# A change to a kernel

A Trainium2 kernel in raw Bass. Each change is traced through the code before it is run; then its result is given, and at the end why.

## The inputs

From the reference program:

~~~python
kernel_name = 'mk_decoder_postln_d2_seqx_r4_0cd960'
~~~

The reference program's inputs, by name, type and shape:

~~~text
x: float32 [8, 256, 512]
ctx_2048: float32 [8, 256, 512]
mask_Bx1x2048_fk1: float32 [8, 1, 512]
L0_attn_q_out: float32 [512, 512]
L0_attn_k_out: float32 [512, 512]
L0_attn_v_out: float32 [512, 512]
L0_attn_w_out: float32 [512, 512]
L0_xattn_Wq: float32 [256, 256]
L0_xattn_bq: float32 [256]
L0_xattn_Wk: float32 [256, 256]
L0_xattn_bk: float32 [256]
L0_xattn_Wv: float32 [256, 256]
L0_xattn_bv: float32 [256]
L0_ffn_W_router: float32 [512, 8]
L0_ffn_W_gate: float32 [512, 1376]
L0_ffn_W_up: float32 [512, 1376]
L0_ffn_W_down: float32 [1376, 512]
L0_ffn_sA_gate: float32 [512, 8]
L0_ffn_sB_gate: float32 [8, 1376]
L0_ffn_sA_up: float32 [512, 8]
L0_ffn_sB_up: float32 [8, 1376]
L0_ffn_sA_down: float32 [1376, 8]
L0_ffn_sB_down: float32 [8, 512]
L0_ffn_A_gate: float32 [8, 512, 8]
L0_ffn_B_gate: float32 [8, 8, 1376]
L0_ffn_A_up: float32 [8, 512, 8]
L0_ffn_B_up: float32 [8, 8, 1376]
L0_ffn_A_down: float32 [8, 1376, 8]
L0_ffn_B_down: float32 [8, 8, 512]
L0_ffn_expert_bias: float32 [8]
L1_attn_W_dq: float32 [512, 128]
L1_attn_W_uq: float32 [128, 512]
L1_attn_q_ln_g: float32 [128]
L1_attn_q_ln_b: float32 [128]
L1_attn_W_dkv: float32 [512, 128]
L1_attn_W_ukv: float32 [128, 1024]
L1_attn_kv_ln_g: float32 [128]
L1_attn_kv_ln_b: float32 [128]
L1_attn_W_o: float32 [512, 512]
L1_xattn_Wq: float32 [512, 2048]
L1_xattn_Wk: float32 [512, 512]
L1_xattn_Wv: float32 [512, 512]
L1_xattn_Wo: float32 [2048, 512]
L1_xattn_q_norm_w: float32 [128]
L1_xattn_k_norm_w: float32 [128]
L1_ffn_router_w: float32 [512, 8]
L1_ffn_gate_w: float32 [8, 512, 512]
L1_ffn_up_w: float32 [8, 512, 512]
L1_ffn_down_w: float32 [8, 512, 512]
L1_ffn_shared_gate_w: float32 [512, 512]
L1_ffn_shared_up_w: float32 [512, 512]
L1_ffn_shared_down_w: float32 [512, 512]
~~~

## The kernel

This version passes the check below. Parts that the changes do not touch are left out, as marked.

~~~python
from contextlib import ExitStack
import concourse.bass as bass
from concourse import mybir
F32 = mybir.dt.float32
BF16 = mybir.dt.bfloat16
F32R = mybir.dt.float32r
ALU = mybir.AluOpType
ACT = mybir.ActivationFunctionType
AX = mybir.AxisListType
P = 128
B = 8
T = 256
D = 512
KC = D // P
TT = T // P
TURNS = B // 2
H = 16
DH = D // H
# ... lines 19 to 21 left out
    def __init__(self, base, turn, turns, first=0):
        self.base, self.per, self.at, self.first = base, [0] * 8, {}, first
        for use, bank in turn:
            self.at[use] = (bank, self.per[bank])
            self.per[bank] += 1
        self.after = [n + turns * per for n, per in zip(base, self.per)]
    def bank(self, use):
        return self.at[use][0]
    def before(self, use, turn):
        bank, nth = self.at[use]
        return turn * self.per[bank] + (self.base[bank] + nth - self.first * self.per[bank])
class Segments:
# ... lines 34 to 37 left out
        self.after, self.now = self.last.after, self.loop
    def bank(self, use):
        return self.now.bank(use)
    def before(self, use, turn):
        return self.now.before(use, turn)
    def walk(self, engine, front, sequence):
# ... lines 44 to 46 left out
        with engine.Fori(0, TURNS - 1) as turn:
            sequence(turn, 0, (turn, 1, turn))
            sequence(turn, 1, (turn, 0, turn + 1))
        self.now = self.last
        sequence(TURNS - 1, 0, (TURNS - 1, 1, TURNS - 1))
        sequence(TURNS - 1, 1, None)
# ... lines 53 to 58 stand in the diff
    pairs = [(0, 0), (0, 1), (1, 0)]
    for k, (a, b) in enumerate(pairs):
        ins = pe.matmul(out, stationary[a].bitcast(F32R), moving[b].bitcast(F32R), start=start and k == 0,
                        stop=stop and k == len(pairs) - 1, **more)
    return ins
class Core:
    def __init__(self, nc, ctx):
        self.nc, self.ctx = nc, ctx
        self.banks = ctx.enter_context(nc.psum_tensor("banks", [P, 8, 512], F32))
        self.psum = [self.banks[:, i, :] for i in range(8)]
        self.bank_full = [ctx.enter_context(nc.semaphore(f"bank_full{i}")) for i in range(8)]
        self.bank_free = [ctx.enter_context(nc.semaphore(f"bank_free{i}")) for i in range(8)]
        self.uses = [0] * 8
        self.held, self.held_ctx = [], ctx.enter_context(ExitStack())
        self.ident = ctx.enter_context(nc.sbuf_tensor("ident", [P, P], F32))
        self.ident_bf = ctx.enter_context(nc.sbuf_tensor("ident_bf", [P, P], BF16))
        self.causal = ctx.enter_context(nc.sbuf_tensor("causal", [P, 4, P], BF16))
        self.minus_half = ctx.enter_context(nc.sbuf_tensor("minus_half", [P, 32], F32))
    def semaphore(self, name):
        self.held.append(self.held_ctx.enter_context(self.nc.semaphore(name)))
# ... lines 79 to 87 left out
def constants(core):
    nc = core.nc
    with ExitStack() as ctx:
# ... lines 91 to 93 left out
        def _(pool):
            for bank in range(8):
                pool.sem_inc(core.bank_free[bank], 1)
            pool.memset(core.ident[:, :], 0.0).then_inc(filled, 1)
            pool.memset(core.ident_bf[:, :], 0.0).then_inc(filled, 1)
            pool.memset(core.causal[:, :, :], 0.0).then_inc(filled, 1)
            pool.memset(core.minus_half[:, :], -0.5).then_inc(filled, 1)
            pool.wait_ge(filled, 4)
            pool.affine_select(out=core.ident[:, :], in_=core.ident[:, :], compare_op=ALU.not_equal, fill=1.0,
                               base=0, pattern=[[-1, P]], channel_multiplier=1).then_inc(filled, 1)
            pool.affine_select(out=core.ident_bf[:, :], in_=core.ident_bf[:, :], compare_op=ALU.not_equal,
# ... lines 105 to 109 left out
class Norm:
    def __init__(self, core, name):
# ... lines 112 to 118 left out
        self.loaded = [core.semaphore(f"{name}_x_loaded{u}") for u in range(2)]
# ... lines 120 to 124 left out
def norm_dve(core, norm, uses, turn, u):
    dve = core.nc.vector
    full, free = core.bank_full, core.bank_free
# ... lines 128 to 132 left out
    dve.wait_ge(norm.loaded[u], turn * 16 + 16)
# ... lines 134 to 151 left out
    for j in range(TT):
        dve.wait_ge(norm.rstd_ready, turn * 2 + (u + 1))
        dve.tensor_scalar(z[:, j, :], z[:, j, :], norm.moments[:, j, 0:1], norm.rstd[:, j:j + 1],
                          ALU.subtract, ALU.mult).then_inc(norm.out_ready, 1)
def norm_pool(core, norm, turn, u, steps=Norm.STEPS):
# ... lines 157 to 160 left out
def load_x(core, norm, x_src, b, u):
    core.nc.sync.dma_start(norm.x[:, u], x_src[b].rearrange("(j p) d -> p j d", p=P)).then_inc(norm.loaded[u], 16)
# ... lines 163 to 165 left out
def rows_in_and_out(core, norm, uses, x_src, x_dst, load_context=None, context_free=None):
    sp = core.nc.sync
    def x_free(turn, u):
        bank, n = uses.bank(f"y1.{u}"), uses.before(f"y1.{u}", turn)
# ... lines 170 to 181 left out
            load_x(core, norm, x_src, turn * 2 + (u + 2), u)
            store_x(core, norm, x_dst, turn * 2 + u, turn, u)
    for u in range(2):
# ... lines 185 to 193 stand in the diff
    def front_uses(u):
# ... lines 195 to 213 stand in the diff
    full, free, psum = core.bank_full, core.bank_free, core.psum
    with ExitStack() as ctx:
        core.ctx_stage = ctx
        def sb(tag, shape, dtype=F32):
            return ctx.enter_context(nc.sbuf_tensor(f"{name}_{tag}", shape, dtype))
        def sem(tag):
            return core.semaphore(f"{name}_{tag}")
        norm = Norm(core, name)
        if latent:
# ... lines 223 to 231 left out
            low = sb("low", [P, 4, RANK])
            lowT = sb("lowT", [P, 4, P])
            low_steps = sem("low_steps")
            low_rstd_ready = sem("low_rstd_ready")
        else:
            w_q = sb("w_q", [P, KC, D])
            w_k = sb("w_k", [P, KC, D])
            w_v = sb("w_v", [P, KC, D])
            x_high = sb("x_high", [P, KC, T])
            x_rest = sb("x_rest", [P, KC, T])
            x_steps = sem("x_steps")
# ... lines 243 to 277 stand in the diff
        def wait_full(engine, use, turn):
            engine.wait_ge(full[uses.bank(use)], uses.before(use, turn) + 1)
        def wait_free(engine, use, turn):
# ... lines 281 to 287 stand in the diff
            rows_in_and_out(core, norm, uses, x_src, x_dst)
        @block.gpsimd
        def _(pool):
            if latent:
                pool.dma_start(w_down[:, :, 0:RANK], weights["dq"].rearrange("(c p) n -> p c n", p=P)).then_inc(weights_loaded, 16)
                pool.dma_start(w_down[:, :, RANK:], weights["dkv"].rearrange("(c p) n -> p c n", p=P)).then_inc(weights_loaded, 16)
                pool.dma_start(w_uq[:, :], weights["uq"]).then_inc(weights_loaded, 16)
                pool.dma_start(w_ukv[:, :], weights["ukv"]).then_inc(weights_loaded, 16)
                for j, key in enumerate(("q_g", "kv_g")):
# ... lines 297 to 303 stand in the diff
            def front(turn, u, own):
                if latent:
# ... lines 306 to 319 stand in the diff
                    use = f"xT{j}.{u}"
                    wait_full(act, use, turn)
                    act.copy(xT[:, 2 * j:2 * j + 2, :], psum[uses.bank(use)][:, :].rearrange("p (c t) -> p c t", c=2))\
                        .then_inc(free[uses.bank(use)], 1)
            def take_lowT(turn, u, own):
                use = f"lowT.{u}"
                wait_full(act, use, turn)
                act.wait_ge(weights_loaded, 16 * SMALL)
                for j in range(2):
                    ins = act.activation(lowT[:, 2 * j:2 * j + 2, :],
                                         psum[uses.bank(use)][:, 2 * j * P:(2 * j + 2) * P].rearrange("p (c t) -> p c t", c=2),
                                         ACT.Identity, bias=beta[:, j:j + 1], scale=gamma[:, j:j + 1])
                ins.then_inc(free[uses.bank(use)], 1)
            def front(turn, u, own):
                take_xT(turn, u, own)
                if latent:
                    take_lowT(turn, u, own)
            def sequence(turn, u, following):
                b = turn * 2 + u
                for j in range(2):
                    use = f"q{j}.{u}"
                    wait_full(act, use, turn)
                    act.activation(qT[:, 2 * j:2 * j + 2, :], psum[uses.bank(use)][:, :].rearrange("p (c t) -> p c t", c=2),
                                   ACT.Copy, scale=float(DH) ** -0.5).then_inc(free[uses.bank(use)], 1)
                for j in range(TT):
# ... lines 345 to 374 stand in the diff
                    take_lowT(*following)
            uses.walk(act, front, sequence)
        @block.vector
        def _(dve):
            for key in whole_w:
                dve.wait_ge(loaded[key], 16)
                high_part(dve, high_w[key][:, :, :], whole_w[key][:, :, :]).then_inc(rounded, 1)
                if key in ("q", "k"):
                    split_weight(dve, key)
            def front(turn, u, own):
                b = own * 2 + u
                if not latent:
                    for j in range(2):
                        wait_free(dve, f"xT{j}.{u}", turn)
                    high_part(dve, x_high[:, :, :], xT[:, :, :]).then_inc(x_steps, 1)
                    dve.wait_ge(x_steps, b * 2 + 1)
                    subtract(dve, x_rest[:, :, :], xT[:, :, :], x_high[:, :, :]).then_inc(x_steps, 1)
                    return
                use = f"low.{u}"
# ... lines 394 to 408 left out
                for part in range(4):
                    j, t = part // 2, part % 2
                    ins = dve.tensor_scalar(low[:, part, :], bank[:, (2 * t + j) * P:(2 * t + j + 1) * P],
                                            low_moments[:, part, 0:1], low_rstd[:, part:part + 1],
                                            ALU.subtract, ALU.mult)
# ... lines 414 to 477 stand in the diff
            uses.walk(dve, front, sequence)
        @block.tensor
        def _(pe):
            if latent:
                pe.wait_ge(weights_loaded, 16 * SMALL)
            def done(ins, use):
                ins.then_inc(full[uses.bank(use)], 1)
            def wait_split(key):
                pe.wait_ge(*split_of(key))
            def transpose_x(turn, u, own):
                pe.wait_ge(norm.loaded[u], own * 16 + 16)
                for j in range(2):
                    use = f"xT{j}.{u}"
                    wait_bank(pe, use, turn)
                    for c in range(2):
                        for t in range(TT):
                            d = 2 * j + c
                            ins = pe.transpose(psum[uses.bank(use)][:, (c * TT + t) * P:(c * TT + t + 1) * P],
                                               norm.x[:, u, t, d * P:(d + 1) * P], core.ident[:, :])
                    done(ins, use)
            def low_product(turn, u, own):
                for j in range(2):
                    wait_free(pe, f"xT{j}.{u}", turn)
                use = f"low.{u}"
# ... lines 502 to 506 left out
                done(ins, use)
            def transpose_low(turn, u, own):
                use = f"low.{u}"
                wait_free(pe, use, turn)
                use = f"lowT.{u}"
                wait_bank(pe, use, turn)
                for part in range(4):
                    ins = pe.transpose(psum[uses.bank(use)][:, part * P:(part + 1) * P], low[:, part, :], core.ident[:, :])
                done(ins, use)
            def front(turn, u, own):
                transpose_x(turn, u, own)
                if latent:
                    low_product(turn, u, own)
                    transpose_low(turn, u, own)
            def sequence(turn, u, following):
                b = turn * 2 + u
                if latent:
                    wait_bank(pe, f"v1.{u}", turn)
                else:
                    pe.wait_ge(x_steps, b * 2 + 2)
                for key in ("q", "k"):
                    for j in range(2):
                        use = f"{key}{j}.{u}"
                        wait_bank(pe, use, turn)
                        for m in range(2):
                            cols = slice((2 * j + m) * P, (2 * j + m + 1) * P)
                            out = psum[uses.bank(use)][:, m * T:(m + 1) * T]
                            if latent:
                                w, low_x = (w_uq, lowT[:, 0:2, :]) if key == "q" else (w_ukv, lowT[:, 2:4, :])
# ... lines 536 to 543 left out
                        done(ins, use)
                for t in range(TT):
                    use = f"v{t}.{u}"
                    wait_bank(pe, use, turn)
                    if latent:
                        ins = pe.matmul(psum[uses.bank(use)][:, :], lowT[:, 2 + t, :], w_ukv[:, D:2 * D], start=True, stop=True)
                    else:
                        wait_split("v")
                        for c in range(KC):
# ... lines 553 to 610 stand in the diff
                    low_product(*following)
# ... lines 612 to 630 stand in the diff
                if latent and following:
                    transpose_low(*following)
            uses.walk(pe, front, sequence)
SIZE = T
CH = SIZE // H
POS = D
PT = POS // P
# ... lines 638 to 658 left out
def xattn_schedule(has_next, only_lead=False):
    steps = []
    def add(step):
        primed = step[0].endswith("'") or step[0].startswith("project")
        if has_next if primed else not only_lead:
            steps.append(step)
# ... lines 665 to 670 left out
        for kind, at in (("maxima", MAXIMA_AT), ("shift", SHIFT_AT)):
# ... lines 672 to 690 left out
def cross_attention_masked(core, name, x_src, ctx_src, x_dst, mask, mask_cols, onehot, weights):
# ... lines 692 to 712 left out
    before = BankUses(core.uses, listed("a", first_steps, ring), 1)
    looped = BankUses(before.after, listed("0", middle, ring) + listed("1", middle, ring), TURNS - 1)
    ending = BankUses(looped.after, listed("0", middle, ring) + listed("1", last, ring), 1)
    core.uses = ending.after
    full, free, psum = core.bank_full, core.bank_free, core.psum
    with ExitStack() as ctx:
        core.ctx_stage = ctx
        def sb(tag, shape, dtype=F32):
            return ctx.enter_context(nc.sbuf_tensor(f"{name}_{tag}", shape, dtype))
        def sem(tag):
            return core.semaphore(f"{name}_{tag}")
        norm = Norm(core, name)
        context = sb("context", [P, 2, TT, POS])
# ... lines 726 to 731 left out
        w_q = sb("w_q", [P, TT, SIZE])
        w_k = sb("w_k", [P, TT, SIZE])
        w_v = sb("w_v", [P, TT, SIZE])
# ... lines 735 to 743 left out
        minus_max = sb("minus_max", [P, 2, 4, PT])
# ... lines 745 to 747 left out
        probs = sb("probs", [P, 8, POS])
        heads_out = sb("heads_out", [P, 2, POS])
        inverse = sb("inverse", [P, POS])
# ... lines 751 to 772 left out
        class At:
            def __init__(self, uses, tag, turn, b, u):
                self.uses, self.tag, self.turn, self.b, self.u = uses, tag, turn, b, u
            def bank(self, use):
                return self.uses.bank(self.tag + use)
            def wait_bank(self, engine, use):
                engine.wait_ge(free[self.bank(use)], self.uses.before(self.tag + use, self.turn) + 1)
            def wait_full(self, engine, use):
                engine.wait_ge(full[self.bank(use)], self.uses.before(self.tag + use, self.turn) + 1)
            def wait_free(self, engine, use):
                engine.wait_ge(free[self.bank(use)], self.uses.before(self.tag + use, self.turn) + 2)
# ... lines 784 to 795 left out
        def _(sp):
# ... lines 797 to 801 left out
            def load(b, u):
                sp.dma_start(context[:, u], ctx_src[b].rearrange("(j p) d -> p j d", p=P)).then_inc(context_loaded[u], 16)
                sp.dma_start(target_mask[:, u, :], mask[b].unsqueeze(0).broadcast_to([P, POS])).then_inc(context_loaded[u], 16)
# ... lines 805 to 808 left out
            def stack(w, b, u):
# ... lines 810 to 818 left out
                sp.dma_start(stacked[w][u][MASK_ROW:MAX_ROW],
                             mask_dram[w, b].unsqueeze(1).broadcast_to([len(PAIRS), H, POS])).then_inc(stacked_ready[w][u], 16)
# ... lines 821 to 856 left out
        def _(act):
# ... lines 858 to 864 left out
            def run(steps, at, b, u):
                for kind, n in steps:
                    if kind == "exp":
                        if n >= 8:
                            c, s = divmod((n - 8) // 4, PT)
                            if s == PT - 1:
                                at.wait_full(act, f"context{c}")
# ... lines 872 to 876 left out
                    if kind in ("shift", "shift'"):
# ... lines 878 to 880 left out
                        act.copy(max_rows[:, n % 2, :], psum[7].bitcast(BF16)[0:PARTS * 4, 0:POS]).then_inc(free[7], 1)
# ... lines 882 to 885 left out
                    if kind in ("project q", "project k") and n in (1, 3):
# ... lines 887 to 891 left out
                        act.copy(parts[:, w, part], (whole, rest)[part][:, :, :]).then_inc(part_ready[part], 1)
                    if kind == "project v":
                        at.wait_free(act, "project v0")
# ... lines 895 to 899 left out
                    if kind == "context" and n % 4 == 3:
                        c = n // 4
                        at.wait_full(act, f"context{c}")
                        act.copy(heads_out[:, c % 2, :], psum[6]).then_inc(free[6], 1)
            every_sequence(act, run)
        @block.vector
        def _(dve):
            dve.wait_ge(masks_loaded, 16)
            dve.tensor_scalar(mask_rest[:, 0, 0], mask_rows[:, :], NEG / SCALE, None, ALU.mult).then_inc(mask_split, 1)
            dve.tensor_scalar(mask_rest[:, 1, 0], mask_rows[:, :], 1.0, None, ALU.subtract).then_inc(mask_split, 1)
# ... lines 910 to 917 left out
            def run(steps, at, b, u):
                nb = b + 1
                for kind, n in steps:
# ... lines 921 to 925 left out
                    if kind in ("maxima", "maxima'"):
# ... lines 927 to 932 left out
                        dve.tensor_tensor(max_rest[:, :, :], by_tile, max_parts[:, :, 0, :], ALU.subtract).then_inc(max_steps, 1)
# ... lines 934 to 936 left out
                        dve.tensor_tensor(max_parts[:, :, 2, :], max_rest[:, :, :], max_parts[:, :, 1, :], ALU.subtract).then_inc(max_steps, 1)
# ... lines 938 to 1082 left out
E = 8
# ... lines 1084 to 1087 left out
NLP = 96
# ... lines 1089 to 1109 left out
def feed_forward_lora(core, name, x_src, x_dst, weights):
# ... lines 1111 to 1120 left out
    uses = BankUses(core.uses, turn_uses, TURNS)
    core.uses = uses.after
    full, free, psum = core.bank_full, core.bank_free, core.psum
    with ExitStack() as ctx:
        core.ctx_stage = ctx
        def sb(tag, shape, dtype=F32):
            return ctx.enter_context(nc.sbuf_tensor(f"{name}_{tag}", shape, dtype))
        def sem(tag):
            return core.semaphore(f"{name}_{tag}")
# ... lines 1130 to 1138 left out
        bias = sb("bias", [P, E])
# ... lines 1140 to 1148 left out
        scores = sb("scores", [P, TT, E])
# ... lines 1150 to 1155 left out
        low = sb("low", [P, TT, 2, NLP])
        lowT = sb("lowT", [NLP, 2, T])
# ... lines 1158 to 1176 left out
        def wait_bank(engine, use, turn):
            engine.wait_ge(free[uses.bank(use)], uses.before(use, turn) + 1)
        def wait_full(engine, use, turn):
            engine.wait_ge(full[uses.bank(use)], uses.before(use, turn) + 1)
        def wait_free(engine, use, turn):
            engine.wait_ge(free[uses.bank(use)], uses.before(use, turn) + 2)
        def columns(k):
            return slice(k * PART, min((k + 1) * PART, F0))
        def width(j):
# ... lines 1186 to 1324 left out
        def _(pe):
            pe.wait_ge(first_loaded, 32)
            with pe.Fori(0, TURNS) as turn:
                for u in range(2):
                    def done(ins, use):
                        ins.then_inc(full[uses.bank(use)], 1)
# ... lines 1331 to 1349 left out
                    def dense(j):
# ... lines 1351 to 1358 left out
                        for g, (high, rest) in enumerate(((w_gate, gate_rest), (w_up, up_rest))):
                            for c in range(KC):
                                split_matmul(pe, psum[uses.bank(use)][0:m, g * T:(g + 1) * T], (high[:, c, cols], rest[:, c, cols]),
                                             (x_high[:, c, :], x_rest[:, c, :]), start=g == 0 and c == 0, stop=False,
                                             skip_group_check=True)
# ... lines 1364 to 1396 left out
                    for t in range(TT):
# ... lines 1398 to 1411 left out
                        ins = pe.matmul(psum[uses.bank(use)][:, :], hAT[:, t * P:(t + 1) * P], b_down[:, :], start=False, stop=True,
                                        skip_group_check=True)
                        done(ins, use)
HD = 128
G = 4
HG = H // G
S1 = 256
QUEUE = 3
def cross_attention_grouped(core, name, x_src, ctxT_src, x_dst, weights):
# ... lines 1421 to 1436 left out
    uses = BankUses(core.uses, turn_uses, TURNS)
    core.uses = uses.after
    full, free, psum = core.bank_full, core.bank_free, core.psum
    with ExitStack() as ctx:
        core.ctx_stage = ctx
        def sb(tag, shape, dtype=F32):
            return ctx.enter_context(nc.sbuf_tensor(f"{name}_{tag}", shape, dtype))
        def sem(tag):
            return core.semaphore(f"{name}_{tag}")
        norm = Norm(core, name)
        w_q = sb("w_q", [P, KC, H * HD])
        w_k = sb("w_k", [P, KC, G * HD])
        w_v = sb("w_v", [P, KC, G * HD])
        w_o = sb("w_o", [P, H, D])
        gains = sb("gains", [P, 2])
        gain = sb("gain", [P, 1])
        context = sb("context", [P, 2, KC, S1])
# ... lines 1454 to 1459 left out
        qT = sb("qT", [P, 2, HG, T])
        k_rows = sb("k_rows", [P, TT, G * HD])
        kT = sb("kT", [P, G, S1])
        v = sb("v", [P, TT, G * HD])
        row_max = sb("row_max", [P, H, TT])
        minus_max = sb("minus_max", [P, H, TT])
        probs = sb("probs", [P, QUEUE, TT, S1])
        probsT = sb("probsT", [P, QUEUE, TT, T])
        sums = sb("sums", [P, H, TT])
        inverse = sb("inverse", [P, H, TT])
        inverse_rows = sb("inverse_rows", [P, QUEUE, TT, P])
        spread = sb("spread", [P, 2, T])
        ctxT = sb("ctxT", [P, H, T])
# ... lines 1473 to 1482 left out
        max_ready = sem("max_ready")
        inverted = sem("inverted")
        inverse_spread = sem("inverse_spread")
        def wait_bank(engine, use, turn):
            engine.wait_ge(free[uses.bank(use)], uses.before(use, turn) + 1)
        def wait_full(engine, use, turn):
            engine.wait_ge(full[uses.bank(use)], uses.before(use, turn) + 1)
        def wait_free(engine, use, turn):
            engine.wait_ge(free[uses.bank(use)], uses.before(use, turn) + 2)
# ... lines 1492 to 1509 left out
        def _(act):
# ... lines 1511 to 1519 left out
            with act.Fori(0, TURNS) as turn:
                for u in range(2):
# ... lines 1522 to 1558 left out
                    for s in range(H + 2):
                        if s < H:
# ... lines 1561 to 1564 left out
                            for t in range(TT):
                                ins = act.activation(probs[:, s % QUEUE, t, :], psum[uses.bank(use)][:, t * S1:(t + 1) * S1], ACT.Exp,
                                                     bias=minus_max[:, s, t:t + 1], scale=rroot[:, s // HG, s % HG, t:t + 1],
                                                     accum_out=sums[:, s, t:t + 1])
# ... lines 1569 to 1652 left out
        def _(pe):
            with pe.Fori(0, TURNS) as turn:
                for u in range(2):
                    b = turn * 2 + u
                    def done(ins, use):
                        ins.then_inc(full[uses.bank(use)], 1)
                    def rows(use, left, w, cols):
# ... lines 1660 to 1769 left out
NS = NT + E - 1
ROUTER = 96
AT_ONCE = 4
BUFFERS = 3
# ... lines 1774 to 1781 left out
def mixture(core, name, x_src, x_dst, slot_x, slot_y, weights):
    nc, psum = core.nc, core.psum
    XT, GATE, UP, DOWN = 0, 2, 4, 6
    LAST = NT + NS - 1
    with ExitStack() as ctx:
        def sb(tag, shape, dtype=F32):
            return ctx.enter_context(nc.sbuf_tensor(f"{name}_{tag}", shape, dtype))
        def sem(tag):
            return core.semaphore(f"{name}_{tag}")
        rows = sb("rows", [P, NT + NS, D])
# ... lines 1792 to 1801 left out
        before = sb("before", [P, P], BF16)
# ... lines 1803 to 1815 left out
        index = sb("index", [P, NT], mybir.dt.uint32)
# ... lines 1817 to 1868 left out
        def _(sp):
# ... lines 1870 to 1877 left out
            done = []
            for e in range(E):
# ... lines 1880 to 1882 left out
                if e == BUFFERS:
                    done = [sp.value_load(expert_end[0:1, k:k + 1], min_val=NT, max_val=NT + NS) for k in range(E - BUFFERS)]
# ... lines 1885 to 1973 left out
        def _(dve):
# ... lines 1975 to 2071 left out
            def normalise(k):
                for t in range(k * GROUP, (k + 1) * GROUP):
                    if t == k * GROUP:
                        dve.wait_ge(rstd_ready, k + 1)
                    dve.tensor_scalar(rows[:, t, :], rows[:, t, :], moments[:, t, 0:1], rstd[:, t:t + 1],
                                      ALU.subtract, ALU.mult).then_inc(out_ready, 1)
# ... lines 2078 to 2188 left out
        core = Core(nc, ctx)
# ... lines 2190 to 2224 left out
        for key, name in names.items():
            laid[f"{short}_{key}"] = i[prefix + name]
    for key, value in ffn0_layout(i).items():
# ... lines 2228 to 2240 left out
~~~

## The check

Each version is built for the chip and then run in the instruction-level simulator with its race detector on. The run must end, and the outputs must be finite and agree with the reference within bounds. A version can fail by a data race, a semaphore race, a deadlock, NaN or inf, wrong values, a read of memory that it has not written, or a refusal by the build. The simulator fills memory that was never written with NaN and refuses most reads of bytes that still belong to an earlier tile.

## Change 1, to the kernel above

~~~diff
--- before.py
+++ after.py
@@ -53,6 +53,8 @@
         self.now = self.loop
 def high_part(engine, out, x):
     return engine.tensor_copy(out.bitcast(F32R), x)
+def high_part_act(act, out, x):
+    return act.copy(out.bitcast(F32R), x)
 def subtract(engine, out, x, part):
     return engine.tensor_tensor(out.bitcast(F32R), x, part, ALU.subtract)
 def split_matmul(pe, out, stationary, moving, start, stop, **more):
@@ -185,9 +187,11 @@
         store_x(core, norm, x_dst, 2 * (TURNS - 1) + u, TURNS - 1, u)
     for u in range(2):
         sp.wait_ge(norm.stored[u], 16 * TURNS + 1)
-UNITS = 12
+PAIRS_OF_HEADS = H // 2
 LAG = 3
-FRONT_AT = UNITS + 1
+FRONT_AT = PAIRS_OF_HEADS + 1
+RING = 4
+SPAN = 3 * P
 RANK = D // 4
 def self_attention(core, name, x_src, x_dst, weights, latent):
     nc = core.nc
@@ -195,19 +199,19 @@
         xT = [(f"xT0.{u}", 0), (f"xT1.{u}", 1)]
         return (xT, [(f"low.{u}", 2)], [(f"lowT.{u}", 3)]) if latent else (xT, [], [])
     def sequence_uses(u, following):
-        out = [(f"q0.{u}", 6), (f"q1.{u}", 7), (f"k0.{u}", 0), (f"k1.{u}", 1), (f"v0.{u}", 2), (f"v1.{u}", 3)]
+        out = [(f"q0.{u}", 0), (f"q1.{u}", 1), (f"k0.{u}", 2), (f"k1.{u}", 3), (f"v0.{u}", 6), (f"v1.{u}", 7)]
         xT, low, lowT = front_uses(1 - u) if following else ([], [], [])
-        for n in range(UNITS + LAG + 1):
-            if n < UNITS:
-                out.append((f"S{n}.{u}", n % 4))
-            if LAG <= n < UNITS + LAG:
-                out.append((f"T{n - LAG}.{u}", 4 + n % 2))
+        for n in range(PAIRS_OF_HEADS + LAG + 1):
+            if n < PAIRS_OF_HEADS:
+                out += [(f"S{n}_{i}.{u}", 2 * (n % 2) + i) for i in range(2)]
+            if LAG <= n < PAIRS_OF_HEADS + LAG:
+                out.append((f"T{n - LAG}.{u}", 4))
             m = n - LAG - 1
-            if m >= 0 and m % 3 == 2:
-                out += [(f"R{m // 3}.{u}", 7), (f"O{m // 3}.{u}", 6)]
+            if m >= 0 and m % 2 == 1:
+                out.append((f"O{m // 2}.{u}", 6 + m // 2 % 2))
             if n == FRONT_AT:
                 out += xT
-        return out + low + [(f"y0.{u}", 4), (f"y1.{u}", 5)] + lowT
+        return out + low + [(f"y0.{u}", 6), (f"y1.{u}", 7)] + lowT
     uses = Segments(core.uses, [use for group in front_uses(0) for use in group],
                     sequence_uses(0, True) + sequence_uses(1, True), sequence_uses(0, True) + sequence_uses(1, False))
     core.uses = uses.after
@@ -243,35 +247,30 @@
         w_o = sb("w_o", [P, KC, D])
         xT = sb("xT", [P, KC, T])
         qT = sb("qT", [P, 4, T])
-        k_of_head = sb("k_of_head", [P, H, T])
+        kT = sb("kT", [P, 4, T])
         v = sb("v", [P, TT, D])
-        minus_max = sb("minus_max", [P, UNITS, 4])
-        sums = sb("sums", [P, 4, 8])
-        inverse = sb("inverse", [P, 4, 8])
-        inverse_rows = sb("inverse_rows", [P, 2, 8, DH])
-        probs = sb("probs", [P, 3, 512])
-        probsT = sb("probsT", [P, 2, 4, 3 * P])
-        spread = sb("spread", [P, 2, T])
-        ctxT = sb("ctxT", [P, 4, T])
-        if not latent:
-            ctx_high = sb("ctx_high", [P, 4, T])
-            ctx_rest = sb("ctx_rest", [P, 4, T])
-            ctx_steps = sem("ctx_steps")
-        whole_w = {} if latent else {"q": w_q, "k": w_k, "v": w_v, "o": w_o}
+        minus_max = sb("minus_max", [P, PAIRS_OF_HEADS, 2, TT])
+        sums = sb("sums", [P, PAIRS_OF_HEADS, 2, TT])
+        inverse = sb("inverse", [P, PAIRS_OF_HEADS, 2, TT])
+        probs = sb("probs", [P, RING, 2, SPAN])
+        probsT = sb("probsT", [P, 2, 4, SPAN])
+        ctx_high = sb("ctx_high", [P, 4, T])
+        ctx_rest = sb("ctx_rest", [P, 4, T])
+        ctx_rounded = sem("ctx_rounded")
+        whole_w = {"o": w_o} if latent else {"q": w_q, "k": w_k, "v": w_v, "o": w_o}
         high_w = {key: sb(f"w_{key}_high", [P, KC, D]) for key in whole_w}
         rest_w = {key: sb(f"w_{key}_rest", [P, KC, D]) for key in whole_w}
-        loaded = {key: sem(f"w_{key}_loaded") for key in {**whole_w, "o": w_o}}
-        if not latent:
-            rounded = sem("w_rounded")
-            split_by = [sem("w_split_by_dve"), sem("w_split_by_pool")]
+        loaded = {key: sem(f"w_{key}_loaded") for key in whole_w}
+        rounded = sem("w_rounded")
+        split_by = {"dve": sem("w_split_by_dve"), "pool": sem("w_split_by_pool")}
+        order_of_split = {"o": ("pool", 1)} if latent else {"q": ("dve", 1), "k": ("dve", 2), "v": ("pool", 1), "o": ("pool", 2)}
         def split_of(key):
-            n = "qkvo".index(key)
-            return split_by[n // 2], n % 2 + 1
+            engine, n = order_of_split[key]
+            return split_by[engine], n
         weights_loaded = sem("weights_loaded")
-        k_cleared = sem("k_cleared")
         max_ready = sem("max_ready")
         inverse_ready = sem("inverse_ready")
-        inverse_spread = sem("inverse_spread")
+        normalised = sem("normalised")
         SMALL = 8
         def wait_bank(engine, use, turn):
             engine.wait_ge(free[uses.bank(use)], uses.before(use, turn) + 1)
@@ -281,7 +280,7 @@
             engine.wait_ge(free[uses.bank(use)], uses.before(use, turn) + 2)
         block = ctx.enter_context(nc.Block())
         def split_weight(engine, key):
-            engine.wait_ge(rounded, "qkvo".index(key) + 1)
+            engine.wait_ge(rounded, list(whole_w).index(key) + 1)
             subtract(engine, rest_w[key][:, :, :], whole_w[key][:, :, :], high_w[key][:, :, :]).then_inc(split_of(key)[0], 1)
         @block.sync
         def _(sp):
@@ -297,7 +296,6 @@
                     pool.dma_start(gamma[:, j:j + 1], weights[key].rearrange("(p a) -> p a", a=1)).then_inc(weights_loaded, 16)
                 for j, key in enumerate(("q_b", "kv_b")):
                     pool.dma_start(beta[:, j:j + 1], weights[key].rearrange("(p a) -> p a", a=1)).then_inc(weights_loaded, 16)
-            pool.memset(k_of_head[:, :, :], 0.0).then_inc(k_cleared, 1)
             for key in ("v", "o"):
                 if key in whole_w:
                     split_weight(pool, key)
@@ -306,14 +304,27 @@
                     pool.wait_ge(low_steps, (own * 2 + u) * 4 + 4)
                     pool.tensor_tensor(low_rstd[:, :], low_vareps[:, :], core.minus_half[:, 0:4], ALU.pow)\
                         .then_inc(low_rstd_ready, 1)
+            def normalise(b, p):
+                pool.wait_ge(inverse_ready, b * PAIRS_OF_HEADS + (p + 1))
+                pool.tensor_tensor(probs[:, p % RING, 0, 0:P], probs[:, p % RING, 0, 0:P],
+                                   inverse[:, p, 0, 0:1].broadcast_to([P, P]), ALU.mult)
+                for i in range(2):
+                    if i == 1:
+                        pool.tensor_scalar(probs[:, p % RING, i, 0:P], probs[:, p % RING, i, 0:P],
+                                           inverse[:, p, i, 0:1], None, ALU.mult)
+                    ins = pool.tensor_scalar(probs[:, p % RING, i, P:SPAN], probs[:, p % RING, i, P:SPAN],
+                                             inverse[:, p, i, 1:2], None, ALU.mult)
+                ins.then_inc(normalised, 1)
             def sequence(turn, u, following):
+                for p in range(PAIRS_OF_HEADS):
+                    normalise(turn * 2 + u, p)
                 if following:
                     front(*following)
                 norm_pool(core, norm, turn, u)
             uses.walk(pool, front, sequence)
         @block.scalar
         def _(act):
-            for key, w in {**whole_w, "o": w_o}.items():
+            for key, w in whole_w.items():
                 act.dma_start(w[:, :, :], weights[key].rearrange("(c p) n -> p c n", p=P)).then_inc(loaded[key], 16)
             def take_xT(turn, u, own):
                 for j in range(2):
@@ -345,30 +356,28 @@
                     use = f"v{j}.{u}"
                     wait_full(act, use, turn)
                     act.copy(v[:, j, :], psum[uses.bank(use)][:, :]).then_inc(free[uses.bank(use)], 1)
-                def exps(n):
-                    use, c, k = f"S{n}.{u}", n // 3, n % 3
-                    act.wait_ge(max_ready, b * UNITS + (n + 1))
-                    if n >= 3:
-                        wait_full(act, f"T{n - 3}.{u}", turn)
-                    heads, width = (4, P) if k == 0 else (2, T)
-                    for i in range(heads):
-                        at = i if k == 0 else 4 + 2 * (k - 1) + i
-                        ins = act.activation(probs[:, n % 3, i * width:(i + 1) * width],
-                                       psum[uses.bank(use)][:, i * width:(i + 1) * width], ACT.Exp,
-                                       bias=minus_max[:, n, i:i + 1], accum_out=sums[:, c, at:at + 1])
-                    ins.then_inc(free[uses.bank(use)], 1)
-                def spread_out(c):
-                    use = f"R{c}.{u}"
+                def exps(p):
+                    act.wait_ge(max_ready, b * PAIRS_OF_HEADS + (p + 1))
+                    if p >= RING:
+                        wait_full(act, f"T{p - RING}.{u}", turn)
+                    for i in range(2):
+                        use = f"S{p}_{i}.{u}"
+                        bank = psum[uses.bank(use)]
+                        act.activation(probs[:, p % RING, i, 0:P], bank[:, 0:P], ACT.Exp,
+                                       bias=minus_max[:, p, i, 0:1], accum_out=sums[:, p, i, 0:1])
+                        act.activation(probs[:, p % RING, i, P:SPAN], bank[:, P:SPAN], ACT.Exp,
+                                       bias=minus_max[:, p, i, 1:2], accum_out=sums[:, p, i, 1:2])\
+                            .then_inc(free[uses.bank(use)], 1)
+                def round_ctx(c):
+                    use = f"O{c}.{u}"
                     wait_full(act, use, turn)
-                    if c >= 2:
-                        wait_free(act, f"O{c - 2}.{u}", turn)
-                    act.copy(spread[:, c % 2, :], psum[uses.bank(use)][:, 0:T]).then_inc(free[uses.bank(use)], 1)
-                for n in range(UNITS + LAG + 1):
-                    if n < UNITS:
+                    high_part_act(act, ctx_high[:, c, :], psum[uses.bank(use)][:, 0:T]).then_inc(ctx_rounded, 1)
+                for n in range(PAIRS_OF_HEADS + LAG + 1):
+                    if n < PAIRS_OF_HEADS:
                         exps(n)
                     m = n - LAG - 1
-                    if m >= 0 and m % 3 == 2:
-                        spread_out(m // 3)
+                    if m >= 0 and m % 2 == 1:
+                        round_ctx(m // 2)
                     if n == FRONT_AT and following:
                         take_xT(*following)
                 if latent and following:
@@ -414,64 +423,42 @@
                 ins.then_inc(free[uses.bank(use)], 1)
             def sequence(turn, u, following):
                 b = turn * 2 + u
-                dve.wait_ge(k_cleared, 1)
                 for j in range(2):
                     use = f"k{j}.{u}"
                     wait_full(dve, use, turn)
-                    for i in range(4):
-                        rows = slice(DH * i, DH * i + DH)
-                        ins = dve.tensor_copy(k_of_head[rows, 8 * j + i:8 * j + i + 5:4, :],
-                                              psum[uses.bank(use)][rows, :].rearrange("p (c t) -> p c t", c=2))
-                    ins.then_inc(free[uses.bank(use)], 1)
-                def row_max(n):
-                    use, k = f"S{n}.{u}", n % 3
-                    wait_full(dve, use, turn)
-                    heads = 4 if k == 0 else 2
-                    dve.tensor_reduce(minus_max[:, n, 0:heads],
-                                      psum[uses.bank(use)][:, :].rearrange("p (h s) -> p h s", h=heads),
-                                      AX.X, ALU.max, negate=True).then_inc(max_ready, 1)
-                def probs_out(n):
-                    use, c, k = f"T{n}.{u}", n // 3, n % 3
+                    dve.tensor_copy(kT[:, 2 * j:2 * j + 2, :], psum[uses.bank(use)][:, :].rearrange("p (c t) -> p c t", c=2))\
+                        .then_inc(free[uses.bank(use)], 1)
+                def row_max(p):
+                    for i in range(2):
+                        wait_full(dve, f"S{p}_{i}.{u}", turn)
+                    banks = core.banks[:, 2 * (p % 2):2 * (p % 2) + 2, :]
+                    dve.tensor_reduce(minus_max[:, p, :, 0], banks[:, :, 0:P], AX.X, ALU.max, negate=True)
+                    dve.tensor_reduce(minus_max[:, p, :, 1], banks[:, :, P:SPAN], AX.X, ALU.max, negate=True).then_inc(max_ready, 1)
+                def invert(p):
+                    wait_free(dve, f"S{p}_1.{u}", turn)
+                    dve.reciprocal(inverse[:, p], sums[:, p]).then_inc(inverse_ready, 1)
+                def probs_out(p):
+                    use, c, j = f"T{p}.{u}", p // 2, p % 2
                     wait_full(dve, use, turn)
                     if c >= 2:
                         wait_full(dve, f"O{c - 2}.{u}", turn)
-                    if k == 0:
-                        out = probsT[:, c % 2, :, 0:P]
-                    else:
-                        out = probsT[:, c % 2, 2 * (k - 1):2 * k, P:3 * P]
-                    dve.tensor_copy(out, psum[uses.bank(use)][:, :].rearrange("p (h s) -> p h s", h=4 if k == 0 else 2))\
+                    dve.tensor_copy(probsT[:, c % 2, 2 * j:2 * j + 2, :], core.banks[:, 4:6, 0:SPAN])\
                         .then_inc(free[uses.bank(use)], 1)
-                def invert(c):
-                    wait_free(dve, f"S{3 * c + 2}.{u}", turn)
-                    dve.reciprocal(inverse[:, c, :], sums[:, c, :]).then_inc(inverse_ready, 1)
-                    dve.wait_ge(inverse_ready, b * 4 + (c + 1))
-                    if c >= 2:
-                        wait_full(dve, f"R{c - 2}.{u}", turn)
-                    dve.tensor_copy(inverse_rows[:, c % 2], inverse[:, c, :].unsqueeze(2).broadcast_to([P, 8, DH]))\
-                        .then_inc(inverse_spread, 1)
-                def scale_ctx(c):
+                def rest_of_ctx(c):
                     use = f"O{c}.{u}"
                     wait_full(dve, use, turn)
-                    wait_free(dve, f"R{c}.{u}", turn)
-                    dve.tensor_tensor(ctxT[:, c, :], psum[uses.bank(use)][:, 0:T], spread[:, c % 2, :], ALU.mult)\
-                        .then_inc(free[uses.bank(use)], 1)
-                    if latent:
-                        return
-                    wait_free(dve, use, turn)
-                    high_part(dve, ctx_high[:, c, :], ctxT[:, c, :]).then_inc(ctx_steps, 1)
-                    dve.wait_ge(ctx_steps, b * 8 + (2 * c + 1))
-                    subtract(dve, ctx_rest[:, c, :], ctxT[:, c, :], ctx_high[:, c, :]).then_inc(ctx_steps, 1)
-                for n in range(UNITS + LAG + 1):
-                    if n < UNITS:
+                    dve.wait_ge(ctx_rounded, b * 4 + (c + 1))
+                    subtract(dve, ctx_rest[:, c, :], psum[uses.bank(use)][:, 0:T], ctx_high[:, c, :]).then_inc(free[uses.bank(use)], 1)
+                for n in range(PAIRS_OF_HEADS + LAG + 1):
+                    if n < PAIRS_OF_HEADS:
                         row_max(n)
-                    if LAG <= n < UNITS + LAG:
-                        m = n - LAG
-                        if m % 3 == 2:
-                            invert(m // 3)
-                        probs_out(m)
+                    if 1 <= n <= PAIRS_OF_HEADS:
+                        invert(n - 1)
+                    if LAG <= n < PAIRS_OF_HEADS + LAG:
+                        probs_out(n - LAG)
                     m = n - LAG - 1
-                    if m >= 0 and m % 3 == 2:
-                        scale_ctx(m // 3)
+                    if m >= 0 and m % 2 == 1:
+                        rest_of_ctx(m // 2)
                 if following:
                     front(*following)
                 norm_dve(core, norm, uses, turn, u)
@@ -553,58 +540,55 @@
                             ins = split_matmul(pe, psum[uses.bank(use)][:, :], [part[:, c, t * P:(t + 1) * P] for part in (x_high, x_rest)],
                                                (high_w["v"][:, c, :], rest_w["v"][:, c, :]), start=c == 0, stop=c == KC - 1)
                     done(ins, use)
-                def scores(n):
-                    use, c, k = f"S{n}.{u}", n // 3, n % 3
-                    if n == 0:
-                        for w in ("q0", "q1", "k0", "k1", "v0", "v1"):
+                def scores(p):
+                    c, j = p // 2, p % 2
+                    if p == 0:
+                        for w in ("q0", "q1", "k0", "k1"):
                             wait_free(pe, f"{w}.{u}", turn)
+                    for i in range(2):
+                        use = f"S{p}_{i}.{u}"
+                        wait_bank(pe, use, turn)
+                        pe.matmul(psum[uses.bank(use)][:, 0:SPAN].rearrange("p (k s) -> p k s", k=3)[:, 0:3:2, :], core.ident_bf[:, :],
+                                  core.causal[:, 0:2, :], start=True, stop=False, skip_group_check=True)
+                    for t in range(TT):
+                        for i in range(2):
+                            use, rows = f"S{p}_{i}.{u}", slice(DH * (2 * j + i), DH * (2 * j + i) + DH)
+                            ins = pe.matmul(psum[uses.bank(use)][:, 0:P] if t == 0 else psum[uses.bank(use)][:, P:SPAN],
+                                            qT[rows, c, t * P:(t + 1) * P], kT[rows, c, 0:(t + 1) * P],
+                                            start=False, stop=True, skip_group_check=True)
+                            if t == 1:
+                                done(ins, use)
+                def transposes(p):
+                    use = f"T{p}.{u}"
                     wait_bank(pe, use, turn)
-                    bank = psum[uses.bank(use)]
-                    if k == 0:
-                        pe.matmul(bank[:, :], qT[:, c, 0:P], k_of_head[:, 4 * c:4 * c + 4, 0:P], start=True, stop=False)
-                        ins = pe.matmul(bank[:, :], core.ident_bf[:, :], core.causal[:, :, :], start=False, stop=True)
-                    else:
-                        h = 4 * c + 2 * (k - 1)
-                        pe.matmul(bank[:, :], qT[:, c, P:T], k_of_head[:, h:h + 2, :], start=True, stop=False)
-                        ins = pe.matmul(bank[:, :].rearrange("p (h s) -> p h s", h=2)[:, :, P:T], core.ident_bf[:, :],
-                                        core.causal[:, 0:2, :], start=False, stop=True)
-                    done(ins, use)
-                def transposes(n):
-                    use, c, k = f"T{n}.{u}", n // 3, n % 3
-                    wait_bank(pe, use, turn)
-                    wait_free(pe, f"S{n}.{u}", turn)
-                    for j in range(4):
-                        ins = pe.transpose(psum[uses.bank(use)][:, j * P:(j + 1) * P],
-                                           probs[:, n % 3, j * P:(j + 1) * P], core.ident[:, :])
+                    pe.wait_ge(normalised, b * PAIRS_OF_HEADS + (p + 1))
+                    for i in range(2):
+                        for k in range(3):
+                            ins = pe.transpose(psum[4 + i][:, k * P:(k + 1) * P],
+                                               probs[:, p % RING, i, k * P:(k + 1) * P], core.ident[:, :])
                     done(ins, use)
                 def context(c):
-                    use = f"R{c}.{u}"
-                    wait_bank(pe, use, turn)
-                    pe.wait_ge(inverse_spread, b * 4 + (c + 1))
-                    for t in range(TT):
-                        ins = pe.transpose(psum[uses.bank(use)][:, t * P:(t + 1) * P],
-                                           inverse_rows[:, c % 2, 4 * t:4 * t + 4, :].rearrange("p h d -> p (h d)"),
-                                           core.ident[:, :])
-                    done(ins, use)
                     use = f"O{c}.{u}"
                     wait_bank(pe, use, turn)
-                    for k in (1, 2):
-                        wait_free(pe, f"T{3 * c + k}.{u}", turn)
+                    wait_free(pe, f"T{2 * c + 1}.{u}", turn)
+                    if c == 0:
+                        for w in ("v0", "v1"):
+                            wait_free(pe, f"{w}.{u}", turn)
                     for i in range(4):
                         pe.matmul(psum[uses.bank(use)][DH * i:DH * i + DH, 0:T], v[:, 0, (4 * c + i) * DH:(4 * c + i + 1) * DH],
                                   probsT[:, c % 2, i, 0:T], start=True, stop=False)
                     for i in range(4):
                         ins = pe.matmul(psum[uses.bank(use)][DH * i:DH * i + DH, P:T], v[:, 1, (4 * c + i) * DH:(4 * c + i + 1) * DH],
-                                        probsT[:, c % 2, i, T:3 * P], start=False, stop=True)
+                                        probsT[:, c % 2, i, T:SPAN], start=False, stop=True)
                     done(ins, use)
-                for n in range(UNITS + LAG + 1):
-                    if n < UNITS:
+                for n in range(PAIRS_OF_HEADS + LAG + 1):
+                    if n < PAIRS_OF_HEADS:
                         scores(n)
-                    if LAG <= n < UNITS + LAG:
+                    if LAG <= n < PAIRS_OF_HEADS + LAG:
                         transposes(n - LAG)
                     m = n - LAG - 1
-                    if m >= 0 and m % 3 == 2:
-                        context(m // 3)
+                    if m >= 0 and m % 2 == 1:
+                        context(m // 2)
                     if n == FRONT_AT and following:
                         transpose_x(*following)
                 if latent and following:
@@ -612,19 +596,10 @@
                 for t in range(TT):
                     use = f"y{t}.{u}"
                     wait_bank(pe, use, turn)
-                    if latent:
-                        pe.wait_ge(loaded["o"], 16)
-                        if t == 0:
-                            wait_free(pe, f"O3.{u}", turn)
-                    else:
-                        wait_split("o")
+                    wait_split("o")
                     for c in range(4):
-                        if latent:
-                            ins = pe.matmul(psum[uses.bank(use)][:, :], ctxT[:, c, t * P:(t + 1) * P], w_o[:, c, :],
-                                            start=c == 0, stop=c == 3)
-                            continue
                         if t == 0 and c >= 2:
-                            pe.wait_ge(ctx_steps, b * 8 + (2 * c + 2))
+                            wait_free(pe, f"O{c}.{u}", turn)
                         ins = split_matmul(pe, psum[uses.bank(use)][:, :], [part[:, c, t * P:(t + 1) * P] for part in (ctx_high, ctx_rest)],
                                            (high_w["o"][:, c, :], rest_w["o"][:, c, :]), start=c == 0, stop=c == 3)
                     done(ins, use)
~~~

### Trace

**Step 1. The diff, hunk by hunk.**
- Helpers: `high_part_act` is added, an ACT copy into an F32R view.
- Constants: `UNITS = 12` gives way to `PAIRS_OF_HEADS = 8`, `FRONT_AT = 9`, `RING = 4`, `SPAN = 384`.
- Bank table: q0, q1 move from 6, 7 to 0, 1; k0, k1 from 0, 1 to 2, 3; v0, v1 from 2, 3 to 6, 7. `S{p}_{i}` takes `2 * (p % 2) + i`, T takes 4, O takes 6 or 7, y takes 6, 7, and R goes.
- Buffers: `kT`, `probs` [P,4,2,384], `probsT`, `sums`, `inverse`, `ctx_high`, `ctx_rest`; `whole_w` holds "o" in the latent form.
- Split order: `list(whole_w).index(key)` and `order_of_split`.
- Pool: the `k_cleared` memset goes and `normalise` is added.
- ACT: `exps` per head pair, `round_ctx`.
- DVE: kT copies, `row_max`, `invert`, `probs_out`, `rest_of_ctx`.
- PE: `scores`, `transposes`, `context`, and the y products from ctx_high and ctx_rest.

**Step 2. Order of uses per bank.** With n from 0 to 11, bank 0 sees q0, S0_0, S2_0, S4_0, S6_0, then xT0 at n = 9. Bank 3 sees k1, S1_1, S3_1, S5_1, S7_1, then lowT. Bank 6 sees v0, O0, O2, y0; bank 7 sees v1, O1, O3, y1. PE issues them in that order, so the counts from `before` agree.

**Step 3. Scores.** Does the mask survive accumulation? The identity matmul has `start=True` on columns 0:128 and 256:384. The PSUM page says it clears the bits of the whole bank. The t = 0 product adds onto 0:128. The t = 1 product over 128:384 overwrites 128:256, whose bits are clear, and adds on 256:384. The i = 0 and i = 1 row tiles go to separate banks, as the row-tile rule needs. This is correct.

**Step 4. Softmax chain.** `row_max(p)` waits for both S banks and reads `[P, 2, 128]` and `[P, 2, 256]`. `exps(p)` waits for `max_ready` at b*8+p+1. `invert(p)` waits for S{p}_1 to be freed, which is the last of four ACT activations. ACT is strict FIFO, so all four sums are written. Pool then waits for `inverse_ready`; its operands are all SBUF, its five regions are disjoint, and each Q7 core takes them in order, so `normalised` on the last one covers them. Each probs region is scaled once: i = 0 low by the `tensor_tensor`, i = 1 low by the guarded `tensor_scalar`, and both high parts in the loop.

**Step 5. Ring reuse.** At p = 4, `exps` rewrites slot 0 after `wait_full(act, f"T{p - RING}.{u}", turn)`, so PE has read it. At p = 0 of the next sequence, ACT has already waited for q0 full, which PE issued after the previous sequence's T7. `inverse` is rewritten only after S of the next sequence, and PE issues that after `pe.wait_ge(normalised, ...)`. Both close.

**Step 6. Bank 5.** T writes `psum[4 + i]` but counts only bank 4. The single copy `core.banks[:, 4:6, 0:SPAN]` reads both banks and frees bank 4, so bank 5 follows it within the stage. Use of bank 5 by a neighbouring stage rests on each stage's own Block, whose end is not printed.

**Step 7. Context and output.** ACT rounds O; DVE waits `ctx_rounded` at b*4+c+1 before it reads the same bank, then frees it. The y0 product waits for bank 6, freed by `rest_of_ctx(2)`, which follows c = 0 and 1 on DVE; c = 2, 3 have `wait_free(pe, f"O{c}.{u}", turn)`. For progress, `exps(4)` needs T0, which PE issues at n = 3 after S3; T0 needs `invert(0)` at DVE's n = 1. No cycle shows. The latent split gives "o" `rounded` 1 and Pool count 1, which match.

**Step 8. Waits that relied on the old banks.** Which unchanged waits name a use whose bank moved? PE's `sequence` still opens with:
`if latent: wait_bank(pe, f"v1.{u}", turn)`.
In the old table v1 lay in bank 3, directly after lowT in the same bank. Waiting for v1's bank therefore meant waiting for the ACT increment in `take_lowT`: `ins.then_inc(free[uses.bank(use)], 1)` on lowT's bank 3. That ordered the SBUF writes of `lowT` before PE's reads.

Now v1 lies in bank 7. At turn 0, u = 0, the front holds only xT0, xT1, low and lowT in banks 0 to 3. Bank 7's count is still the base from before the stage, so the wait is met without anything done by this front.

**Step 9. Does another wait order the read?** After `transpose_low` is issued, PE goes to key "q":
- q0 waits for bank 0, whose previous use is xT0, freed by ACT in `take_xT`, before `take_lowT`.
- q1 waits for bank 1, freed by xT1, again in `take_xT`.
- The operand is `(w_uq, lowT[:, 0:2, :]) if key == "q"`.
- k0 waits for bank 2, previous use low, freed by DVE, and reads `lowT[:, 2:4, :]`.
- k1 is the first use to wait for bank 3, where lowT was freed.

So q0, q1 and k0 read `lowT` with nothing after the ACT activations that write it. PE itself made the transposes, but ACT must still wait for their full semaphore, read PSUM and write SBUF. Nothing stops PE from reading first.

**Step 10. A middle trip.** In a later sequence, bank 7's previous use is y1. PE issues `low_product(*following)`, y0, y1, then `transpose_low(*following)`. The y1 product precedes the lowT transposes, so freeing y1 cannot imply that lowT was copied. The race recurs each time, with stale values from the preceding batch element in the buffer.

**Step 11. What is not visible.** Lines 536 to 543 and the stage calls are left out. The diff does not alter those lines, and the printed v1 wait is the one the old table tied to lowT. A latent call is not printed, but `latent` has full weights and a changed path. The non-latent branch keeps `pe.wait_ge(x_steps, b * 2 + 2)` and is unharmed.

**Step 12. Weighing.** The remaining rewrite closes: scores, ring, normalisation, context and output are ordered. The fault is the unchanged v1 wait, which after the bank move no longer covers lowT. PE reads and ACT writes of `lowT` are unordered from the first latent sequence. The first read could also meet unwritten bytes, and wrong values would follow; but the missing order holds on every schedule and the race detector is on. The forecast is a data race on `lowT`.

Verdict before the run: it fails with a data race (chance of passing: 8 in 100).

### Result

The version read memory that it had not written, or went out of bounds.

~~~text
RuntimeError: Attempt to read data for sbuf tensor a1_lowT (id: 130) accessed memory that's potentially conflicting with
  - f0_w_gate (line 1102, 
~~~

## Trying a fix

Steps 8 and 9 found this. The message's `a1_lowT` is the latent operand that PE reads behind the stale `v1` wait; `f0_w_gate`, line 1102, is the earlier tile whose bytes ACT had not yet overwritten. The message is cut there. `k1` now directly follows `lowT` in bank 3.

~~~diff
--- before.py
+++ after.py
@@ -509,5 +509,5 @@
                 b = turn * 2 + u
                 if latent:
-                    wait_bank(pe, f"v1.{u}", turn)
+                    wait_bank(pe, f"k1.{u}", turn)
                 else:
                     pe.wait_ge(x_steps, b * 2 + 2)
~~~

Bank 3's free count for `k1` includes the increment of `take_lowT`, in the front and across both halves of the loop, where `lowT.0` belongs to the preceding trip. PE has issued the transposes before it waits, so ACT can proceed and no cycle arises. No count or space changes. The remaining risk is a second fault in left-out lines or in the rewritten chain, which steps 3 to 7 found closed. Chance of passing: 88 in 100.

The patched version passed the check.

The pass confirms that the early read of `lowT` was the fault and that no second one hid behind it in this check; the patched version was not run on a chip. The patch cures the fault: its wait on bank 3 counts the release in `take_lowT`. It gives back the order that the old wait gave and gives up no part of the change; `v1` keeps its own wait. No printed line shows another place to mend.

## Why change 1 failed

The deciding rule is the printed check's refusal of bytes that still belong to an earlier tile. Before the change, v1 followed lowT in bank 3, so the wait for that bank also ordered the SBUF buffer. A chip would be harmed too: the Trainium skill's page "Trainium Architecture — The Big Picture" says that engines run in parallel and synchronize only through semaphores.

The trace in hindsight. Steps 8 and 9 found the cause; step 12 chose the wrong symptom. It granted that "The first read could also meet unwritten bytes" but set that behind the race because "the missing order holds on every schedule and the race detector is on". It assumed, without checking, that the race report comes before the refused read.

The case of step 8, turn 0 with u = 0, is the first use of `lowT` in the stage. Following time there decides it: PE needs nothing more after `transpose_low`, since `low_product` has already waited for both xT banks. ACT still has to wait for those transposes and then run the activation that writes the columns that q0 reads. The early read was therefore likely to find bytes that ACT had not yet written, and the message shows that it did. Step 10's stale values concern later sequences, which the failing run did not reach.

Step 4 also miscounts: `normalise` scales four regions of `probs` in four instructions, not five, as that step's own list shows; they are disjoint, so its conclusion stands.

To carry over. When a change moves PSUM uses between banks, recheck every unchanged wait that names a moved use or a use whose predecessor in its bank has changed: it may have ordered an SBUF buffer through the bank's former occupant. If the first trip then reads a buffer not yet written, weigh the refused read before the race.
